# A change to a kernel

A Trainium2 kernel in raw Bass. Each change is traced through the code before it is run; then its result is given, and at the end why.

## The inputs

The reference program's inputs, by name, type and shape:

~~~text
x: float32 [3125, 256]
src: int32 [53125]
dst: int32 [53125]
L0_gnn_W_gcn: float32 [256, 256]
L0_gnn_b_gcn: float32 [256]
L0_gnn_W_V: float32 [256, 256]
L0_ffn_W_gat: float32 [256, 16]
L0_ffn_att_src: float32 [4, 4]
L0_ffn_att_dst: float32 [4, 4]
L0_ffn_b_gat: float32 [16]
L0_ffn_ln_gamma: float32 [16]
L0_ffn_ln_beta: float32 [16]
L0_ffn_W1: float32 [4, 256, 512]
L0_ffn_b1: float32 [4, 512]
L0_ffn_W2: float32 [4, 512, 256]
L0_ffn_b2: float32 [4, 256]
L0_ffn_edge_index: int32 [2, 32768]
L1_gnn_W1: float32 [256, 256]
L1_gnn_b1: float32 [256]
L1_gnn_W2: float32 [256, 256]
L1_gnn_att_src: float32 [256]
L1_gnn_att_dst: float32 [256]
L1_gnn_b2: float32 [256]
L1_ffn_Wr: float32 [256, 8]
L1_ffn_br: float32 [8]
L1_ffn_W1: float32 [8, 256, 256]
L1_ffn_b1: float32 [8, 256]
L1_ffn_g1: float32 [8, 256]
L1_ffn_be1: float32 [8, 256]
L1_ffn_m1: float32 [8, 256]
L1_ffn_v1: float32 [8, 256]
L1_ffn_W2: float32 [8, 256, 256]
L1_ffn_b2: float32 [8, 256]
L1_ffn_g2: float32 [8, 256]
L1_ffn_be2: float32 [8, 256]
L1_ffn_m2: float32 [8, 256]
L1_ffn_v2: float32 [8, 256]
L1_ffn_Wo: float32 [8, 256, 256]
L1_ffn_bo: float32 [8, 256]
L2_gnn_W0: float32 [256, 256]
L2_gnn_a_src0: float32 [4, 64]
L2_gnn_a_dst0: float32 [4, 64]
L2_gnn_b0: float32 [256]
L2_gnn_gamma0: float32 [256]
L2_gnn_beta0: float32 [256]
L2_gnn_W1: float32 [256, 256]
L2_gnn_a_src1: float32 [1, 256]
L2_gnn_a_dst1: float32 [1, 256]
L2_gnn_b1: float32 [256]
L2_ffn_gate_w: float32 [256, 8]
L2_ffn_gate_b: float32 [8]
L2_ffn_w1: float32 [8, 256, 1024]
L2_ffn_b1: float32 [8, 1024]
L2_ffn_w2: float32 [8, 1024, 256]
L2_ffn_b2: float32 [8, 256]
L3_gnn_W1: float32 [256, 256]
L3_gnn_b1: float32 [256]
L3_gnn_g1: float32 [256]
L3_gnn_be1: float32 [256]
L3_gnn_W2: float32 [256, 256]
L3_gnn_b2: float32 [256]
L3_gnn_g2: float32 [256]
L3_gnn_be2: float32 [256]
L3_gnn_W3: float32 [512, 256]
L3_gnn_b3: float32 [256]
L3_gnn_g3: float32 [256]
L3_gnn_be3: float32 [256]
L3_gnn_W4: float32 [256, 256]
L3_gnn_b4: float32 [256]
L3_gnn_g4: float32 [256]
L3_gnn_be4: float32 [256]
L3_gnn_W5: float32 [256, 256]
L3_gnn_b5: float32 [256]
L3_gnn_g5: float32 [256]
L3_gnn_be5: float32 [256]
L3_ffn_router_w1: float32 [256, 128]
L3_ffn_router_b1: float32 [128]
L3_ffn_router_w2: float32 [128, 6]
L3_ffn_router_b2: float32 [6]
L3_ffn_expert_w1: float32 [6, 256, 256]
L3_ffn_expert_b1: float32 [6, 256]
L3_ffn_expert_w2: float32 [6, 256, 256]
L3_ffn_expert_b2: float32 [6, 256]
L3_ffn_expert_w3: float32 [6, 256, 256]
L3_ffn_expert_b3: float32 [6, 256]
~~~

## The kernel

This version passes the check below. Parts that the changes do not touch are left out, as marked.

~~~python
from contextlib import ExitStack, contextmanager
import concourse.bass as bass
from concourse import mybir
F32 = mybir.dt.float32
I32 = mybir.dt.int32
U32 = mybir.dt.uint32
U8 = mybir.dt.uint8
BF16 = mybir.dt.bfloat16
ALU = mybir.AluOpType
ACT = mybir.ActivationFunctionType
AX = mybir.AxisListType.X
ds = bass.ds
P = 128
N = 3125
T = -(-N // P)
# ... lines 16 to 20 left out
T2 = N2 // P
G2 = 4
E1 = 53125
NCH1 = -(-E1 // P)
# ... lines 25 to 28 left out
ROUTED = 8 * 512
SEM0 = 150
@contextmanager
def stage(nc, name, *names):
    with ExitStack() as cx:
        sems = [cx.enter_context(nc.semaphore(f"{name}_{s}", num=SEM0 + i)) for i, s in enumerate(names)]
        with nc.Block() as block:
            yield (block, *sems)
# ... lines 37 to 44 left out
class Scope:
# ... lines 46 to 51 left out
    def sb(self, name, shape, dt=F32):
        return self.cx.enter_context(self.nc.sbuf_tensor(f"{self.tag}_{name}", shape, dt))
    def ps(self, name, shape, dt=F32):
        return self.cx.enter_context(self.nc.psum_tensor(f"{self.tag}_{name}", shape, dt))
# ... lines 56 to 59 left out
    return ap.rearrange("p (t o) -> p t o", o=1).to_broadcast([a, t, n])
def over_mid(ap, t):
    a, n = ap.shape
    return ap.rearrange("p (o n) -> p o n", o=1).to_broadcast([a, t, n])
class Order:
    def __init__(self, n_edges, n_pad, sorted_cols):
# ... lines 66 to 72 stand in the diff
        self.runs = s.sb(f"runs{w}", [P, 2, w // 2 + w])
        self.first = s.sb(f"first{w}", [P, w])
        self.same = s.sb(f"same{w}", [P, w])
        self.near = s.sb(f"near{w}", [P, w], I32)
        self.ends = s.sb(f"ends{w}", [P, 2])
# ... lines 78 to 90 stand in the diff
    far_key = float(1 << 24) - 2.0
    depth = w.bit_length() - 1
    def flat(b):
        return x[:, b, 1:w + 1]
    n_local = 2 * sum(range(1, depth + 1))
    def steps_before(m):
        return n_start + n_local + 2 * sum(i + depth for i in range(1, m))
    @block.tensor
    def _(pe):
        cur = (n_local // 2 + 1) % 2
        more(pe)
        if indeg is not None:
            for k in range(indeg.first):
                indeg.pe_sum(pe, "act", k, first=(k == 0))
        for m in range(1, 8):
            pe.wait_ge(step, steps_before(m))
            for b in range(nb):
                last = pe.matmul(pt[:, 0, b * P:(b + 1) * P], flat(cur)[:, b * P:(b + 1) * P], c.turn_signs[:, m - 1, :],
                                 start=True, stop=True)
            last.then_inc(turned, 1)
            cur = (cur + 1 + m) % 2
            pe.wait_ge(step, steps_before(m) + 2 * m)
            for b in range(nb):
                last = pe.transpose(pt[:, 1, b * P:(b + 1) * P], flat(cur)[:, b * P:(b + 1) * P], c.ident[:])
            last.then_inc(turned, 1)
            cur = (cur + 1 + depth) % 2
            if indeg is not None:
                for k in (2 * m - 2, 2 * m - 1)[0:1 if m == 7 else 2]:
                    indeg.pe_sum(pe, "dve", k)
                if m > 1:
                    indeg.pe_sum(pe, "act", indeg.first + m - 2)
        n = steps_before(8)
        pe.wait_ge(step, n + 2)
        pe.matmul(few[:, 0, 0:1], c.eye_rows[:, NP - 1:NP - 1 + P], o.ends[:, 0:1], start=True, stop=True)
        pe.matmul(few[:, 0, 1:2], c.eye_rows[:, NP + 1:NP + 1 + P], o.ends[:, 1:2], start=True, stop=True
                  ).then_inc(few_ps, 1)
        n += 2 + 2 + 3 + depth
        pe.wait_ge(step, n)
        pe.transpose(few[0:1, 1, 0:P], o.runs[:, depth % 2, w // 2 + w - 1:w // 2 + w], c.ident[:]).then_inc(few_ps, 1)
# ... lines 130 to 149 stand in the diff
        if indeg is not None:
            act.wait_ge(indeg.low_ready, 1)
            more(act)
            for k in range(indeg.first):
                indeg.act_low(act, k)
        for m in range(1, 8):
            act.wait_ge(turned, 2 * m - 1)
            act.activation(flat(1 - cur), pt[:, 0, 0:w], ACT.Copy).then_inc(copied, 1)
            cur = (cur + 1 + m) % 2
            act.wait_ge(turned, 2 * m)
            act.activation(flat(1 - cur), pt[:, 1, 0:w], ACT.Copy).then_inc(copied, 1)
# ... lines 161 to 168 stand in the diff
        def mark(ins):
            nonlocal n
            ins.then_inc(step, 1)
            n += 1
        def pairs(b, low, high):
            dve.wait_ge(step, n)
            mark(dve.tensor_tensor(low(flat(1 - b)), low(flat(b)), high(flat(b)), ALU.min))
            mark(dve.tensor_tensor(high(flat(1 - b)), low(flat(b)), high(flat(b)), ALU.max))
# ... lines 177 to 185 left out
        ready(dve)
        mark(dve.scalar_tensor_tensor(out=flat(0)[:, 0:o.given], in0=ids[0], scalar=float(o.n_pad), in1=ids[1], op0=ALU.mult,
# ... lines 188 to 208 left out
        for m in range(1, 8):
# ... lines 210 to 212 left out
            dve.wait_ge(copied, 2 * m - 1)
# ... lines 214 to 220 left out
            dve.wait_ge(copied, 2 * m)
# ... lines 222 to 227 left out
        dve.wait_ge(few_ps, 1)
# ... lines 229 to 237 left out
        for j in range(depth):
            d = 1 << j
            dve.wait_ge(step, n)
            mark(dve.tensor_tensor(o.runs[:, (j + 1) % 2, pad:], o.runs[:, j % 2, pad:], o.runs[:, j % 2, pad - d:pad + w - d],
                                   ALU.max))
        dve.wait_ge(few_ps, 2)
        mark(dve.tensor_copy(o.row[0:1, 0, 64:], few[0:1, 1, 0:P]))
        for j in range(7):
            d = 1 << j
            dve.wait_ge(step, n)
            mark(dve.tensor_tensor(o.row[0:1, (j + 1) % 2, 64:], o.row[0:1, j % 2, 64:], o.row[0:1, j % 2, 64 - d:64 + P - d],
                                   ALU.max))
        runs = o.runs[:, depth % 2, pad:]
        dve.wait_ge(few_ps, 3)
        mark(dve.tensor_copy(o.carry[:], few[:, 0, 2:3]))
        mark(dve.tensor_scalar(o.near[:], flat(cur), 1.0 / (o.n_pad + 1), 0.25, ALU.mult, ALU.add))
        dve.wait_ge(step, n)
        mark(dve.tensor_scalar(runs, runs, o.carry[:, 0:1], None, ALU.max))
        mark(dve.scalar_tensor_tensor(out=o.first[:], in0=o.near[:], scalar=float(o.n_pad + 1), in1=flat(cur), op0=ALU.mult,
                                      op1=ALU.is_equal))
        mark(dve.scalar_tensor_tensor(out=o.same[:], in0=o.same[:], scalar=float(1 << 24), in1=flat(cur), op0=ALU.mult,
                                      op1=ALU.add))
        dve.wait_ge(step, n)
# ... lines 261 to 269 stand in the diff
            dve.wait_ge(cells_ready, 2)
            mark(dve.tensor_scalar(o.near[:], key, 1.0 / o.n_pad, None, ALU.mult))
            dve.wait_ge(step, n)
            mark(dve.scalar_tensor_tensor(out=dst, in0=o.near[:], scalar=-float(o.n_pad), in1=key, op0=ALU.mult, op1=ALU.add))
            dve.wait_ge(step, n)
            mark(dve.tensor_scalar(flag, dst, 0.0, None, ALU.is_lt))
            dve.wait_ge(step, n)
            mark(dve.scalar_tensor_tensor(out=src, in0=flag, scalar=-1.0, in1=o.near[:], op0=ALU.mult, op1=ALU.add))
            mark(dve.scalar_tensor_tensor(out=dst, in0=flag, scalar=float(o.n_pad), in1=dst, op0=ALU.mult, op1=ALU.add))
            dve.wait_ge(step, n)
            mark(dve.scalar_tensor_tensor(out=o.same[:], in0=key, scalar=-1.0, in1=o.same[:], op0=ALU.mult, op1=ALU.add))
            mark(dve.scalar_tensor_tensor(out=dst, in0=dst, scalar=float(o.n_pad), in1=src, op0=ALU.mult, op1=ALU.add))
            dve.wait_ge(step, n)
# ... lines 283 to 295 stand in the diff
        for j in range(start, end):
# ... lines 297 to 305 stand in the diff
                pool.wait_ge(self.landed[k], 16 * sum(1 for j in range(self.n) if j // self.window % 2 == k))
def scatter_beside(block, beside):
    if beside is not None:
        @block.gpsimd
        def _(pool):
            scatter, start, end = beside
            scatter.run(pool, start, end)
class InDegrees:
    SLICE = 16
    def __init__(self, n_chunks):
        self.n_chunks = n_chunks
        self.slices = n_chunks // self.SLICE
        self.first = 6
        self.of_act = [*range(self.first)] + [self.first + 3 * m for m in range(7)]
# ... lines 320 to 341 left out
        for step in (
            lambda: dve.tensor_scalar(whole, dst, 1.0 / P, None, ALU.mult),
            lambda: dve.scalar_tensor_tensor(out=low, in0=whole, scalar=-float(P), in1=dst, op0=ALU.mult, op1=ALU.add),
            lambda: dve.tensor_scalar(high, low, 0.0, None, ALU.is_lt),
            lambda: dve.scalar_tensor_tensor(out=low, in0=high, scalar=float(P), in1=low, op0=ALU.mult, op1=ALU.add),
            lambda: dve.scalar_tensor_tensor(out=high, in0=high, scalar=-1.0, in1=whole, op0=ALU.mult, op1=ALU.add),
# ... lines 348 to 377 left out
    def pe_sum(self, pe, eng, k, first=False, last_one=False):
# ... lines 379 to 385 left out
def mask_and_degrees(nc, tag, table, nt, gt, far, ident, degree, beside=None):
    n_pad = nt * P
    ngr = -(-nt // 4)
    table2 = table[0:n_pad * n_pad, 0].rearrange("(r n) -> r n", n=n_pad)
    with Scope(nc, tag) as s:
        panel = s.sb("panel", [P, gt, nt, P])
        turned = s.sb("turned", [P, ngr, 4 * P])
        mask = s.sb("mask", [P, gt, n_pad], BF16)
        part = s.sb("part", [P, nt, ngr])
        pt = s.ps("pt", [P, ngr, 4 * P])
        with stage(nc, tag, *[f"panel_in{u}" for u in range(gt)], *[f"mask_out{u}" for u in range(gt)],
                   "panel_free", "turned_ps", "copied", "masked", "summed") as (block, *sems):
            panel_in, mask_out = sems[:gt], sems[gt:2 * gt]
            panel_free, turned_ps, copied, masked, summed = sems[2 * gt:]
# ... lines 400 to 405 left out
            def _(sp):
# ... lines 407 to 410 left out
                def store_mask(k, u):
                    sp.wait_ge(masked, (k * gt + u + 2) * ngr)
                    sp.dma_start(far[ds((k * gt + u) * P, P), :], mask[:, u, :]).then_inc(mask_out[u], 16)
# ... lines 414 to 425 left out
            def _(pe):
                pe.sem_inc(panel_free, gt)
                with pe.Fori(0, nt // gt) as k:
                    for u in range(gt):
                        j = k * gt + u
                        pe.wait_ge(panel_in[u], (k + 1) * 16)
                        for q in range(ngr):
                            pe.wait_ge(copied, j * ngr + q + 1)
# ... lines 434 to 440 left out
            def _(act):
                act.sem_inc(copied, ngr)
                act.sem_inc(masked, ngr)
                with act.Fori(0, nt // gt) as k:
                    for u in range(gt):
                        j = k * gt + u
                        for q in range(ngr):
# ... lines 448 to 450 left out
                            act.activation(turned[:, q, 0:n], pt[:, q, 0:n], ACT.Copy,
                                           accum_out=part[:, ds(j, 1), q]).then_inc(copied, 1)
            @block.vector
            def _(dve):
                with dve.Fori(0, nt // gt) as k:
                    for u in range(gt):
                        j = k * gt + u
                        dve.wait_ge(mask_out[u], (k + 1) * 16)
                        for q in range(ngr):
                            n = (min(4 * q + 4, nt) - 4 * q) * P
                            dve.wait_ge(copied, j * ngr + q + 1 + ngr)
                            dve.tensor_scalar(mask[:, u, 4 * q * P:4 * q * P + n], turned[:, q, 0:n], 0.5, FAR,
                                              ALU.is_lt, ALU.mult).then_inc(masked, 1)
                dve.wait_ge(copied, (nt + 1) * ngr)
                if degree is not None:
                    dve.tensor_reduce(degree[:, 0:nt], part[:], AX, ALU.add).then_inc(summed, 1)
def layernorm(nc, tag, c, x, xn, fm=None, unit=False, ahead=(), beside=None):
    with Scope(nc, tag) as s:
# ... lines 469 to 472 left out
        pt = s.ps("pt", [P, 4, KD, 2 * P])
        with stage(nc, tag, "stat", "agg", "eps", "root", "step", "done", "turned", "out") as (
# ... lines 475 to 480 left out
            if ahead:
                @block.sync
                def _(sp):
                    with nc.allow_non_contiguous_dma(reason="short vectors by columns"):
                        for i, pairs in enumerate(ahead):
                            for dst, src in pairs:
                                sp.dma_start(dst, src).then_inc(c.loaded[i], 16)
# ... lines 488 to 523 left out
def turn_tiles(pe, nm, pt, ident, turned, out, written=None):
    for i, t in enumerate(range(0, T, 2)):
# ... lines 526 to 533 left out
        last.then_inc(turned, 1)
def copy_turned(act, pt, fm, turned, out, bias=None, func=ACT.Identity):
    for i, t in enumerate(range(0, T, 2)):
        n = min(2, T - t)
        act.wait_ge(turned, i + 1)
# ... lines 539 to 545 left out
def turn(nc, tag, nm, fm, ident, bias=None, func=ACT.Identity):
    with Scope(nc, tag) as s:
        pt = s.ps("pt", [P, 4, KD, 2 * P])
# ... lines 549 to 575 left out
def product_fm(nc, tag, srcs, w, dst, func, bias, stats=None):
# ... lines 577 to 613 left out
def begin(nc, tag, c, i, *pairs):
    with stage(nc, tag) as (block,):
        @block.sync
        def _(sp):
            for dst, src in pairs:
                sp.dma_start(dst, src).then_inc(c.loaded[i], 16)
                c.n_loaded[i] += 16
def load(nc, tag, *pairs):
    with stage(nc, tag, "loaded") as (block, loaded):
        @block.sync
        def _(sp):
            with nc.allow_non_contiguous_dma(reason="short vectors by columns"):
                for dst, src in pairs:
                    sp.dma_start(dst, src).then_inc(loaded, 16)
            sp.wait_ge(loaded, 16 * len(pairs))
def aggregate(nc, tag, c, table, nt, gt, rhs, width, out, scale=None, plus=False, beside=None):
    n_pad = nt * P
    ng = nt // gt
    cols = gt * P
    table2 = table[0:n_pad * n_pad, 0].rearrange("(r n) -> r n", n=n_pad)
    with Scope(nc, tag) as s:
        counts = s.sb("counts", [P, gt, cols])
        acc = s.ps("acc", [P, gt, 512])
        with stage(nc, tag, *[f"counts_in{u}" for u in range(gt)], "counts_free", "sums_ready", "sums_free") as (block, *sems):
# ... lines 638 to 673 left out
            def _(dve):
                with dve.Fori(0, ng) as g:
                    dve.wait_ge(sums_ready, g + 1)
                    for j in range(gt):
                        if scale is None:
                            ins = dve.tensor_copy(out(g * gt + j, 0), acc[:, j, 0:width])
                        elif plus:
                            ins = dve.scalar_tensor_tensor(
# ... lines 682 to 687 left out
def score_rows(nc, tag, c, ec, heads, nt, src_rows, ed_parts, ones, es_rows):
# ... lines 689 to 693 left out
    with Scope(nc, tag) as s:
# ... lines 695 to 699 left out
        pt = s.ps("pt", [P, 4, 512])
        spread_ps = s.ps("spread", [P, 4, 512])
# ... lines 702 to 788 left out
        self.after, unit_of = {}, {}
        for sp in range(1, len(spans)):
# ... lines 791 to 794 left out
        self.before = {}
# ... lines 796 to 798 left out
def attend_heads(nc, tag, c, table, far, nt, heads, width, rhs, es_rows, ec, src_rows, ed_parts, out, eps, n_counts, lag,
                 ring):
    per = 2
    n_pad = nt * P
    table2 = table[0:n_pad * n_pad, 0].rearrange("(r n) -> r n", n=n_pad)
# ... lines 804 to 807 left out
    nb = nt
# ... lines 809 to 813 left out
        sp, t = divmod(b, nb)
        r, t0, m = spans[sp]
        return sp, t, r, t0, m * P
    with Scope(nc, tag) as s:
# ... lines 818 to 822 left out
        top = s.sb("top", [P, 3, per, 4])
# ... lines 824 to 833 left out
        with stage(nc, tag, *[f"counts_in{k}" for k in range(n_counts)], *[f"mask_in{k}" for k in range(n_mask)],
# ... lines 835 to 841 left out
            def _(sp_):
                for b in range(n_batches):
                    sp, t, r, t0, n = batch(b)
                    for k in looks.before.get(b, ()):
                        if k >= n_mask:
                            sp_.wait_ge(seen, (k - n_mask + 1) * per)
                        to = looks.all[k * per][0]
# ... lines 849 to 887 left out
            def _(pe):
# ... lines 889 to 907 left out
                for b in range(n_batches + lag):
# ... lines 909 to 929 left out
                    if b >= lag:
                        sp, t, r, t0, n = batch(b - lag)
                        for h in range(per):
# ... lines 933 to 936 left out
                            to = acc[32 * h:32 * h + width, h, 0:n] if slim else acc[0:width, h, 0:n]
# ... lines 938 to 989 left out
            def _(dve):
# ... lines 991 to 999 left out
                def finish(sp, k, part):
# ... lines 1001 to 1012 left out
                    else:
                        dve.wait_ge(fin, done + 2)
                        for h in range(nh):
                            last = dve.tensor_tensor(out(t0, m, r * per + k + h), sums[:, h, :, 0:f],
# ... lines 1017 to 1039 left out
def attend(nc, tag, c, table, far, nt, width, rhs, es_rows, ec, ones, out, eps, bias):
    n_pad = nt * P
    table2 = table[0:n_pad * n_pad, 0].rearrange("(r n) -> r n", n=n_pad)
# ... lines 1043 to 1048 left out
        sp, t = divmod(u, nt)
        return sp, t, spans[sp][1], spans[sp][2]
    with Scope(nc, tag) as s:
# ... lines 1052 to 1057 left out
        top = s.sb("top", [P, 3, 4])
# ... lines 1059 to 1067 left out
        spread_ps = s.ps("spread", [P, 2, 512])
        acc = s.ps("acc", [P, 4, 512])
        with stage(nc, tag, *[f"counts_in{k}" for k in range(n_counts)], *[f"mask_in{k}" for k in range(n_mask)],
# ... lines 1071 to 1076 left out
            def _(sp_):
                for u in range(n_units):
                    sp, t, t0, m = unit(u)
                    for k in looks.before.get(u, ()):
                        if k >= n_mask:
                            sp_.wait_ge(seen, k - n_mask + 1)
                        to = looks.all[k][0]
# ... lines 1084 to 1229 left out
def gat(nc, tag, c, fm, w, w_cols, a_src, a_dst, heads, table, far, nt, out, eps, tail=None, bias=None,
        es_given=None, n_counts=None, lag=None, ring=None):
    ch = w_cols // heads
    n_pad = nt * P
# ... lines 1234 to 1281 left out
def top2_gates(nc, tag, c, score, n, gate):
    with Scope(nc, tag) as s:
        prio = s.sb("prio", [P, n])
        top = s.sb("top", [P, T])
# ... lines 1286 to 1315 left out
def softmax(nc, tag, logit, n, bias):
    with Scope(nc, tag) as s:
        top = s.sb("top", [P, T])
        with stage(nc, tag, "step", "shifted", "expd") as (block, step, shifted, expd):
            @block.vector
            def _(dve):
# ... lines 1322 to 1324 left out
                dve.tensor_tensor(logit[:], logit[:], over_last(top[:], n), ALU.subtract).then_inc(shifted, 1)
# ... lines 1326 to 1333 left out
def turn_gates(nc, tag, c, gate, n, gate_fm):
    with Scope(nc, tag) as s:
        pt = s.ps("pt", [n, 4, 4 * P])
        with stage(nc, tag, "turned", "out") as (block, turned, out):
            quads = [(t, min(4, T - t)) for t in range(0, T, 4)]
            @block.tensor
            def _(pe):
                for i, (t, m) in enumerate(quads):
# ... lines 1342 to 1345 left out
                    last.then_inc(turned, 1)
            @block.vector
            def _(dve):
                for i, (t, m) in enumerate(quads):
                    dve.wait_ge(turned, i + 1)
                    dve.tensor_copy(gate_fm[:, t * P:(t + m) * P], pt[:, i % 4, 0:m * P]).then_inc(out, 1)
def experts(nc, tag, c, fm, x, gate, n_e, layers, last_w, last_bias, beside=None):
# ... lines 1353 to 1356 left out
    with Scope(nc, tag) as s:
# ... lines 1358 to 1362 left out
        py = s.ps("py", [P, 4, 512])
        nl = len(layers)
        with stage(nc, tag, "gate_in", "hid_ready", *[f"act{i}" for i in range(nl)], "y_ready", "y_free") as (
                block, *sems):
            gate_in, hid_ready = sems[:2]
            acted = sems[2:2 + nl]
            y_ready, y_free = sems[2 + nl:]
            order = [(0, 0)]
# ... lines 1371 to 1376 left out
            def wait_block(eng, g, nb):
                eng.wait_ge(hid_ready, g * nb_all + (nb_all + nb + 1))
            def wait_y(eng, g, ny):
                eng.wait_ge(y_ready, g * ny_all + (ny_all + ny + 1))
            def wait_acted(eng, g, nb):
                kind, e, m = parts[nb]
                mm = layers[kind][2]
                eng.wait_ge(acted[kind], g * (n_e * mm) + ((n_e * mm if nb >= 0 else 0) + e * mm + m + 1))
            def wait_unused(eng, g, kind, e):
                last, back = (e - nh[kind]) % n_e, e < nh[kind]
                if kind + 1 < nl:
                    wait_block(eng, g, parts.index((kind + 1, last, layers[kind + 1][2] - 1)) - (nb_all if back else 0))
                else:
                    wait_y(eng, g, G1 * (last + 2) - 1 - (ny_all if back else 0))
# ... lines 1391 to 1399 left out
            def _(pe):
# ... lines 1401 to 1405 left out
                with pe.Fori(0, T // G1) as g:
# ... lines 1407 to 1411 left out
                    nb, ny = 0, G1
                    for kind, e in order:
# ... lines 1414 to 1424 left out
                        if kind:
                            wait_acted(pe, g, parts.index((kind - 1, e, layers[kind - 1][2] - 1)))
                        for m in range(mm):
                            wait_acted(pe, g, nb - 2)
# ... lines 1429 to 1437 left out
            def _(act):
                with act.Fori(0, T // G1) as g:
                    for nb, (kind, e, m) in enumerate(parts):
                        _, _, mm, func, scale, bias = layers[kind]
                        if m == 0:
                            wait_unused(act, g, kind, e)
                        wait_block(act, g, nb)
                        act.activation(hid[kind][:, e % nh[kind], m, :].rearrange("p (j n) -> p j n", j=2),
                                       ph[:, nb % 2, :, 0:half], func, bias=bias[:, e, m:m + 1],
                                       scale=1.0 if scale is None else scale[:, e, m:m + 1]).then_inc(acted[kind], 1)
            @block.vector
            def _(dve):
                with dve.Fori(0, T // G1) as g:
                    ny = 0
                    for e in range(-1, n_e):
                        for tt in range(G1):
# ... lines 1454 to 1456 left out
                            if e < 0:
                                ins = dve.tensor_tensor(xt, py[:, ny % 4, 0:D], xt, ALU.add)
                            else:
                                ins = dve.scalar_tensor_tensor(
# ... lines 1461 to 1502 left out
def batchnorm_columns(nc, tag, fm, gamma, beta, scale, shift, given=None, relu=False):
    n = 500
    nb = -(-N // n)
    with Scope(nc, tag) as s:
        stats = s.sb("stats", [P, KD, nb, 6]) if given is None else given
        mv = s.sb("mv", [P, KD, 2])
        with stage(nc, tag, "stat", "eps", "root", "step", "scaled") as (block, stat, eps, root, step, scaled):
            @block.vector
            def _(dve):
# ... lines 1512 to 1515 left out
                if given is None:
                    dve.wait_ge(stat, KD * nb)
# ... lines 1518 to 1537 left out
    pass
def vec_cols(v):
    return v.rearrange("(m p) -> p m", p=P)
def build(nc, a, out):
    size1, size2 = NP * NP, N2 * N2
    table1 = nc.dram_tensor("table1", (size1, 1), F32, kind="Internal").ap()
# ... lines 1544 to 1549 stand in the diff
        c.routed = (nc.dram_tensor("routed_in", (ROUTED + NP, D), F32, kind="Internal").ap(),
                    nc.dram_tensor("routed_out", (ROUTED, D), F32, kind="Internal").ap())
        c.ident = top.sb("ident", [P, P])
        c.zero = top.sb("zero", [1, 512], BF16)
        degree = top.sb("degree", [P, T])
# ... lines 1555 to 1563 stand in the diff
        landed = [[top.cx.enter_context(nc.semaphore(f"edges{i}_landed{k}")) for k in range(2)] for i in (1, 2)]
        table_set = [top.cx.enter_context(nc.semaphore(f"table{i}_set")) for i in (1, 2)]
        far_set = top.cx.enter_context(nc.semaphore("far_set"))
        far_landed = [top.cx.enter_context(nc.semaphore(f"far_landed{k}")) for k in range(2)]
        c.loaded = [top.cx.enter_context(nc.semaphore(f"loaded{i}")) for i in range(2)]
        c.n_loaded = [0, 0]
        c.put_landed = top.cx.enter_context(nc.semaphore("put_landed"))
        c.get_landed = [top.cx.enter_context(nc.semaphore(f"get{g}_landed")) for g in range(T // G1)]
        first = Scope(nc, "first")
        xt0 = first.sb("xt", [P, KD, NP])
        w0 = first.sb("w", [P, 2, KD, D])
        gw = first.sb("gw", [P, KD, D])
# ... lines 1576 to 1587 stand in the diff
        ids = [counting.sb(f"ends{g + 1}", [P, 2, n], I32) for g, n in ((0, NCH1), (1, NCH2))]
        c.signs = counting.sb("signs", [P, 7, P])
        c.turn_signs = counting.sb("turn_signs", [P, 7, P])
        c.odd_signs = counting.sb("odd_signs", [P, P])
        c.places = counting.sb("places", [P, 512])
        c.places2 = counting.sb("places2", [P, 256])
        void = counting.sb("void", [P, NP], BF16)
        void_but_own = counting.sb("void_but_own", [P, P], BF16)
        indeg = InDegrees(NCH1)
# ... lines 1597 to 1603 stand in the diff
                              c.eye_rows[:, NP - t * P:NP - t * P + n_pad]).then_inc(table_set[g], 16)
        sorting = Scope(nc, "sorting1")
        order1.banks(sorting)
        indeg.banks(sorting)
        counted = ("low_ready", "high_made", "squared", "hot_dve", "hot_act", "used_dve", "used_act", "parted")
        with stage(nc, "start", "set", "signs_set", "pad", "xin", "ids_in", "eye", "clear", "void_set", *counted, *order) as (
# ... lines 1610 to 1615 stand in the diff
                pool.memset(c.zero[:], 0.0).then_inc(set_, 1)
                pool.memset(c.signs[:], 1.0).then_inc(set_, 1)
                pool.iota(indeg.lane[:, 0, :], pattern=[[1, P]], base=0, channel_multiplier=0,
                          allow_small_or_imprecise_dtypes=True).then_inc(clear, 1)
                pool.iota(indeg.lane[:, 1, :], pattern=[[-1, P]], base=0, channel_multiplier=0,
                          allow_small_or_imprecise_dtypes=True).then_inc(clear, 1)
                pool.wait_ge(set_, 3)
                pool.affine_select(out=c.ident[:], in_=c.ident[:], compare_op=ALU.not_equal, fill=1.0, base=0,
# ... lines 1624 to 1628 left out
                pool.tensor_tensor(c.odd_signs[:], c.ident[:], c.signs[:, 0, :], ALU.mult).then_inc(signs_set, 1)
# ... lines 1630 to 1633 left out
                for m in range(7):
                    pool.tensor_tensor(c.turn_signs[:, m, :], c.turn_signs[:, m, :] if m < 6 else c.signs[:, m, :],
                                       c.ident[:], ALU.mult).then_inc(signs_set, 1)
                pool.memset(c.eye_rows[:], 0.0).then_inc(eye, 1)
                for o in (order1, order2):
                    for b in range(2):
                        pool.memset(o.runs[:, b, 0:o.w // 2], 0.0).then_inc(clear, 1)
# ... lines 1641 to 1646 left out
                    pool.iota(places[:], pattern=[[1, n]], base=1, channel_multiplier=n,
                              allow_small_or_imprecise_dtypes=True).then_inc(clear, 1)
                pool.memset(nil[:], 0.0).then_inc(void_set, 1)
                pool.memset(void[:], FAR).then_inc(void_set, 1)
                pool.memset(void_but_own[:], FAR).then_inc(void_set, 1)
                pool.wait_ge(void_set, 3)
# ... lines 1653 to 1659 stand in the diff
                for g, ends in enumerate(((a["src"], a["dst"]), (a["L0_ffn_edge_index"][0, :], a["L0_ffn_edge_index"][1, :]))):
                    for i, end in enumerate(ends):
                        sp.dma_start(ids[g][:, i, :], end.rearrange("(p c) -> p c", p=P)).then_inc(ids_in if g == 0 else xin, 16)
                sp.dma_start(x[:, 0:full, :], a["x"][0:full * P, :].rearrange("(t p) d -> p t d", p=P)).then_inc(xin, 16)
                sp.wait_ge(eye, 2)
                set_table(sp, 0, table1, NP)
                for dst, src in ((w0[:, 0], a["L0_gnn_W_gcn"].rearrange("(k p) n -> p k n", p=P)),
                                 (w0[:, 1], a["L0_gnn_W_V"].rearrange("(k p) n -> p k n", p=P)),
                                 (bias0[:], across(a["L0_gnn_b_gcn"], D))):
                    sp.dma_start(dst, src).then_inc(xin, 16)
                sp.wait_ge(pad, 1)
# ... lines 1671 to 1676 stand in the diff
                        sp.dma_start(far1[rows, 0:t * P], void[:, 0:t * P]).then_inc(far_set, 16)
                    sp.dma_start(far1[rows, rows], void_but_own[:]).then_inc(far_set, 16)
                    if t + 1 < T:
                        sp.dma_start(far1[rows, (t + 1) * P:NP], void[:, (t + 1) * P:NP]).then_inc(far_set, 16)
                sp.wait_ge(xin, 16 * 7)
            def ready(dve):
                dve.wait_ge(ids_in, 32)
                dve.wait_ge(signs_set, 1)
            def more(eng):
                eng.wait_ge(signs_set, 14)
# ... lines 1687 to 1693 stand in the diff
        order2.banks(sorting)
        with stage(nc, "sort2", *order) as (block, *sems):
            def nothing(eng):
                pass
            sort_edges(nc, c, block, order2, (ids[1][:, 0, :], ids[1][:, 1, :]), sems, nothing, nothing, cell2, count2)
            @block.gpsimd
            def _(pool):
                scatter1.run(pool, at[-1], scatter1.n)
            @block.sync
            def _(sp):
                sp.wait_ge(table_set[1], 16 * T2)
                sp.wait_ge(far_set, 16 * n_far)
        sorting.__exit__(None, None, None)
        counting.__exit__(None, None, None)
        l0_gnn(nc, c, x, h0, z0, bias0, table1, dinv, scatter2)
        first.__exit__(None, None, None)
        for name, part in PARTS:
            part(nc, c, a, x, (table1, far1, table2, far2), dinv, (scatter2, scatter_far))
        with stage(nc, "end", "out") as (block, out_sem):
            @block.sync
            def _(sp):
                sp.dma_start(out[0:full * P, :].rearrange("(t p) d -> p t d", p=P), x[:, 0:full, :]).then_inc(out_sem, 16)
                sp.dma_start(out[full * P:N, :], x[0:rest, full, :]).then_inc(out_sem, 16)
                sp.wait_ge(out_sem, 32)
def l0_gnn_start(nc, c, x, xt, w, gw, h, z, degree, dinv, scatter, at):
# ... lines 1719 to 1743 left out
    with stage(nc, "dinv", "clamped", "root") as (block, clamped, root):
        @block.vector
        def _(dve):
            dve.tensor_scalar(dinv[:], degree[:], 1e-30, None, ALU.max).then_inc(clamped, 1)
# ... lines 1748 to 1764 left out
def l0_ffn(nc, c, a, x, tables, dinv, scatters):
    hd, ne = 4, 4
    with Scope(nc, "l0f") as s:
# ... lines 1768 to 1782 left out
        with Scope(nc, "l0fb") as q:
# ... lines 1784 to 1793 left out
            with stage(nc, "l0f_score", "step", "ready", "root") as (block, step, ready, root):
                @block.vector
                def _(dve):
# ... lines 1797 to 1804 left out
                    dve.tensor_scalar(v[:], v[:], 1.0 / n, 1e-5, ALU.mult, ALU.add).then_inc(ready, 1)
# ... lines 1806 to 1815 left out
                def _(act):
                    act.wait_ge(ready, 1)
# ... lines 1818 to 1846 left out
def l1_ffn(nc, c, a, x, tables, dinv, scatters):
    ne = 8
    f = "L1_ffn_"
    with Scope(nc, "l1f") as s:
# ... lines 1851 to 1868 left out
        with stage(nc, "l1f_bn", "step", "ready", "root") as (block, step, ready, root):
            @block.vector
            def _(dve):
                link = Link(dve, step)
                dve.tensor_scalar(vec[:, :, 4], vec[:, :, 4], 1e-3, None, ALU.add).then_inc(ready, 1)
# ... lines 1874 to 1880 left out
            def _(act):
                act.wait_ge(ready, 1)
# ... lines 1883 to 1885 left out
def l2_gnn(nc, c, a, x, tables, dinv, scatters):
    f = "L2_gnn_"
    with Scope(nc, "l2g") as s:
# ... lines 1889 to 1894 left out
        away = nc.dram_tensor("x_away", (P, T * D), F32, kind="Internal").ap()
# ... lines 1896 to 1907 left out
        with Scope(nc, "l2e") as q:
            low = q.sb("low", [P, KD, NP])
            with stage(nc, "l2g_elu", "step", "ready", "expd") as (block, step, ready, expd):
                @block.vector
                def _(dve):
                    for k in range(KD):
# ... lines 1914 to 1916 left out
                        dve.tensor_scalar(low[:, k, :], xt[:, k, :], 0.0, None, ALU.min).then_inc(ready, 1)
# ... lines 1918 to 1923 left out
                def _(act):
                    for k in range(KD):
                        act.wait_ge(ready, k + 1)
# ... lines 1927 to 2019 left out
def routed_experts(nc, tag, c, a, x, xn, put, get, factor, ne, room, fh):
# ... lines 2021 to 2025 left out
    with Scope(nc, tag) as s:
# ... lines 2027 to 2038 left out
        pt = s.ps("pt", [P, KD, room])
        ph = s.ps("ph", [P, 4, room])
        py = s.ps("py", [P, 2, 512])
        with stage(nc, tag, "nought_set", "b1_in", "w_in0", "w_in1", "rows_in0", "rows_in1", "res_out0",
# ... lines 2043 to 2086 left out
            def _(pool):
# ... lines 2088 to 2095 left out
                for t in range(T):
                    pool.indirect_dma_start(y[:, t, :], None, rows_out,
                                            bass.IndirectOffsetOnAxis(ap=get[:, t:t + 1], axis=0),
                                            bounds_check=ne * room - 1, oob_is_err=True
# ... lines 2100 to 2206 left out
def unturn(nc, tag, fm, nm, ident, add=False):
    with Scope(nc, tag) as s:
        pt = s.ps("pt", [P, 8, 512])
# ... lines 2210 to 2283 left out
~~~

## The check

Each version is built for the chip and then run in the instruction-level simulator with its race detector on. The run must end, and the outputs must be finite and agree with the reference within bounds. A version can fail by a data race, a semaphore race, a deadlock, NaN or inf, wrong values, a read of memory that it has not written, or a refusal by the build. The simulator fills memory that was never written with NaN and refuses most reads of bytes that still belong to an earlier tile.

## Change 1, to the kernel above

~~~diff
--- before.py
+++ after.py
@@ -66,7 +66,7 @@
         self.n_pad, self.w = n_pad, sorted_cols
         self.blocks = sorted_cols // P
         self.given = -(-n_edges // P)
-        self.full = -(-n_edges // sorted_cols)
+        self.full = self.given * P // sorted_cols
     def buffers(self, s):
         w = self.w
         self.x = s.sb(f"x{w}", [P, 2, w + 2])
@@ -78,13 +78,13 @@
         self.row = s.sb(f"row{w}", [1, 2, 64 + P])
         self.carry = s.sb(f"carry{w}", [P, 1])
         self.near_key = s.sb(f"near_key{w}", [P, w]) if w == 512 else None
+        self.staged = [s.sb(f"staged_{k}{w}", [P, w], dt) for k, dt in (("cell", U32), ("count", F32), ("far", U32))
+                       ] if w == 512 else None
     def banks(self, s):
         self.pt = s.ps(f"pt{self.w}", [P, 2, 512])
         self.few = s.ps(f"few{self.w}", [P, 2, 512])
-    def column(self, j):
-        return j % self.blocks, j // self.blocks
-def sort_edges(nc, c, block, o, ids, sems, ready, more, cell, count, indeg=None, degree=None, turned_cell=None):
-    step, turned, copied, few_ps, cells_ps, cells_ready = sems
+def sort_edges(nc, c, block, o, ids, sems, ready, more, cell, count, indeg=None, degree=None, far_cell=None, spread=None):
+    step, turned, copied, few_ps, cells_ready, away, cells_in = sems
     n_start = 4 if indeg is None else 5
     w, nb = o.w, o.blocks
     x, pt, few = o.x, o.pt, o.few
@@ -130,20 +130,8 @@
         n += 1 + 7
         pe.wait_ge(step, n)
         pe.matmul(few[:, 0, 2:3], o.row[0:1, 1, 63:63 + P], c.ident[0:1, 0:1], start=True, stop=True).then_inc(few_ps, 1)
-        n += 7
-        pe.wait_ge(step, n)
-        for b in range(nb):
-            pe.transpose(pt[:, 0, b * P:(b + 1) * P], o.same[:, b * P:(b + 1) * P], c.ident[:])
-        for b in range(nb):
-            last = pe.transpose(pt[:, 1, b * P:(b + 1) * P], o.first[:, b * P:(b + 1) * P], c.ident[:])
-        last.then_inc(cells_ps, 1)
         if indeg is not None:
             indeg.pe_sum(pe, "act", indeg.first + 6, last_one=True)
-            pe.wait_ge(step, steps_before(8) + (2 + 2 + 3 + depth) + (1 + 7) + 7 + 9)
-            pe.wait_ge(cells_ready, 2)
-            for b in range(nb):
-                last = pe.transpose(pt[:, 0, b * P:(b + 1) * P], o.near_key[:, b * P:(b + 1) * P], c.ident[:])
-            last.then_inc(cells_ps, 1)
     @block.scalar
     def _(act):
         cur = (n_local // 2 + 1) % 2
@@ -161,8 +149,16 @@
             cur = (cur + 1 + depth) % 2
             if indeg is not None:
                 indeg.act_low(act, indeg.first + m - 1)
-        act.wait_ge(cells_ps, 1)
-        act.activation(count[:].rearrange("p b n -> p (b n)"), pt[:, 1, 0:w], ACT.Copy).then_inc(cells_ready, 1)
+        if spread is not None:
+            pieces = ((0, cell, 1, 0), (1, count, 2, 0), (2, far_cell, 3, 2))
+            for some in (pieces[0:2], pieces[2:3]):
+                for i, _, made, _ in some:
+                    act.wait_ge(cells_ready, made)
+                    act.dma_start(spread[i].rearrange("(p c) -> p c", c=w), o.staged[i][0:o.full, :]).then_inc(away, 16)
+                act.wait_ge(away, 32 if some[0][0] == 0 else 48)
+                for i, to, _, _ in some:
+                    act.dma_start(to[:], spread[i].rearrange("(p c) -> p c", p=P)).then_inc(cells_in, 16)
+            act.wait_ge(cells_in, 48)
     @block.vector
     def _(dve):
         n = 0
@@ -261,9 +257,10 @@
         mark(dve.scalar_tensor_tensor(out=runs, in0=runs, scalar=-1.0, in1=c.places[:, 0:w] if nb == 4 else c.places2[:],
                                       op0=ALU.mult, op1=ALU.add))
         dve.wait_ge(step, n)
-        mark(dve.scalar_tensor_tensor(out=o.first[:], in0=runs, scalar=1.0, in1=o.first[:], op0=ALU.add, op1=ALU.add))
-        dve.wait_ge(cells_ps, 1)
-        dve.tensor_copy(cell[:].rearrange("p b n -> p (b n)"), pt[:, 0, 0:w]).then_inc(cells_ready, 1)
+        cell_to, count_to = (cell, count) if spread is None else o.staged[0:2]
+        dve.tensor_copy(cell_to[:], o.same[:]).then_inc(cells_ready, 1)
+        dve.scalar_tensor_tensor(out=count_to[:], in0=runs, scalar=1.0, in1=o.first[:], op0=ALU.add, op1=ALU.add
+                                 ).then_inc(cells_ready, 1)
         if indeg is not None:
             key, src, dst = flat(cur), runs, o.near_key[:]
             flag = o.first[:]
@@ -283,13 +280,13 @@
             mark(dve.tensor_tensor(dst, dst, o.same[:], ALU.add))
             dve.wait_ge(indeg.used["act"], len(indeg.of_act))
             mark(dve.tensor_scalar(degree[:, 0:T], indeg.sums[:, 0:T], 1.0, None, ALU.add))
-            dve.wait_ge(cells_ps, 2)
-            dve.tensor_copy(turned_cell[:].rearrange("p b n -> p (b n)"), pt[:, 0, 0:w]).then_inc(cells_ready, 1)
+            dve.wait_ge(step, n)
+            dve.tensor_copy(o.staged[2][:], dst).then_inc(cells_ready, 1)
 class Scatter:
     def __init__(self, o, table, cell, count, landed, clean, window, open_windows):
         self.o, self.table, self.cell, self.count, self.landed, self.clean = o, table, cell, count, landed, clean
         self.window, self.open = window, open_windows
-        self.n = o.blocks * o.full
+        self.n = o.given
     def run(self, pool, start, end):
         if start == 0:
             pool.wait_ge(*self.clean)
@@ -297,9 +294,8 @@
             k, i = divmod(j, self.window)
             if i == 0 and k >= self.open:
                 pool.wait_ge(self.landed[(k - self.open) % 2], 16 * self.window * ((k - self.open) // 2 + 1))
-            b, p = self.o.column(j)
-            pool.indirect_dma_start(self.table, bass.IndirectOffsetOnAxis(ap=self.cell[:, b, p:p + 1], axis=0),
-                                    self.count(b, p), None, bounds_check=self.o.n_pad * self.o.n_pad - 1,
+            pool.indirect_dma_start(self.table, bass.IndirectOffsetOnAxis(ap=self.cell[:, j:j + 1], axis=0),
+                                    self.count(j), None, bounds_check=self.o.n_pad * self.o.n_pad - 1,
                                     oob_is_err=False).then_inc(self.landed[k % 2], 16)
         if end == self.n:
             for k in range(2):
@@ -1544,6 +1540,8 @@
     table2 = nc.dram_tensor("table2", (size2, 1), F32, kind="Internal").ap()
     far1_cells = nc.dram_tensor("far1", (size1, 1), BF16, kind="Internal").ap()
     far1 = far1_cells[:, 0].rearrange("(r n) -> r n", n=NP)
+    spread = [nc.dram_tensor(f"spread_{k}", (NCH1 * P,), dt, kind="Internal").ap()
+              for k, dt in (("cell", U32), ("count", F32), ("far", U32))]
     far2 = nc.dram_tensor("far2", (N2, N2), BF16, kind="Internal").ap()
     with Scope(nc, "all") as top:
         c = Consts()
@@ -1555,9 +1553,9 @@
         dinv = top.sb("dinv", [P, T])
         x = top.sb("x", [P, T, D])
         order1, order2 = Order(E1, NP, 512), Order(E2, N2, 256)
-        far_cell = top.sb("far_cell", [P, order1.blocks, P], U32)
-        cell2 = top.sb("cell2", [P, order2.blocks, P], U32)
-        count2 = top.sb("count2", [P, order2.blocks, P])
+        far_cell = top.sb("far_cell", [P, order1.given], U32)
+        cell2 = top.sb("cell2", [P, order2.given], U32)
+        count2 = top.sb("count2", [P, order2.given])
         nil = top.sb("nil", [P, 1], BF16)
         full = N // P
         rest = N - full * P
@@ -1576,12 +1574,12 @@
         bias0 = first.sb("bias", [P, D])
         h0 = first.sb("h", [P, T, D])
         z0 = first.sb("z", [P, T, D])
-        cell1 = first.sb("cell1", [P, order1.blocks, P], U32)
-        count1 = first.sb("count1", [P, order1.blocks, P])
+        cell1 = first.sb("cell1", [P, order1.given], U32)
+        count1 = first.sb("count1", [P, order1.given])
         n_far = 3 * T - 2
-        scatter1 = Scatter(order1, table1, cell1, lambda b, p: count1[:, b, p:p + 1], landed[0], (table_set[0], 16 * T), 16, 2)
-        scatter2 = Scatter(order2, table2, cell2, lambda b, p: count2[:, b, p:p + 1], landed[1], (table_set[1], 16 * T2), 8, 1)
-        scatter_far = Scatter(order1, far1_cells, far_cell, lambda b, p: nil[:], far_landed, (far_set, 16 * n_far), 8, 1)
+        scatter1 = Scatter(order1, table1, cell1, lambda j: count1[:, j:j + 1], landed[0], (table_set[0], 16 * T), 16, 2)
+        scatter2 = Scatter(order2, table2, cell2, lambda j: count2[:, j:j + 1], landed[1], (table_set[1], 16 * T2), 8, 1)
+        scatter_far = Scatter(order1, far1_cells, far_cell, lambda j: nil[:], far_landed, (far_set, 16 * n_far), 8, 1)
         at = (12, 38, 66, 70, 100, 130)
         counting = Scope(nc, "counting")
         c.eye_rows = counting.sb("eye_rows", [P, 2 * NP])
@@ -1597,7 +1595,7 @@
         indeg.buffers(counting, h0[:], z0[:])
         order1.buffers(counting)
         order2.buffers(counting)
-        order = ("step", "turned", "copied", "few_ps", "cells_ps", "cells_ready")
+        order = ("step", "turned", "copied", "few_ps", "cells_ready", "away", "cells_in")
         def set_table(eng, g, table, n_pad):
             for t in range(n_pad // P):
                 eng.dma_start(table[0:n_pad * n_pad, 0].rearrange("(r n) -> r n", n=n_pad)[t * P:(t + 1) * P, :],
@@ -1610,6 +1608,7 @@
                 block, set_, signs_set, pad, xin, ids_in, eye, clear, void_set, *sems):
             indeg.bind(*sems[:len(counted)])
             sems = sems[len(counted):]
+            cells_in = sems[-1]
             @block.gpsimd
             def _(pool):
                 pool.memset(c.ident[:], 0.0).then_inc(set_, 1)
@@ -1653,7 +1652,7 @@
                 pool.affine_select(out=void_but_own[:], in_=void_but_own[:], compare_op=ALU.not_equal, fill=0.0, base=0,
                                    pattern=[[-1, P]], channel_multiplier=1).then_inc(void_set, 1)
                 pool.wait_ge(clear, 10)
-                pool.wait_ge(sems[5], 2)
+                pool.wait_ge(cells_in, 32)
                 scatter1.run(pool, 0, at[0])
             @block.sync
             def _(sp):
@@ -1671,6 +1670,7 @@
                 sp.dma_start(x[0:rest, full, :], a["x"][full * P:N, :]).then_inc(xin, 16)
                 set_table(sp, 1, table2, N2)
                 sp.wait_ge(void_set, 4)
+                sp.wait_ge(cells_in, 48)
                 for t in range(T):
                     rows = slice(t * P, (t + 1) * P)
                     if t:
@@ -1687,7 +1687,7 @@
                 eng.wait_ge(eye, 2)
                 eng.wait_ge(clear, 10)
             sort_edges(nc, c, block, order1, (ids[0][:, 0, :], ids[0][:, 1, :]), sems, ready, more, cell1, count1,
-                       indeg, degree, far_cell)
+                       indeg, degree, far_cell, spread)
         sorting.__exit__(None, None, None)
         l0_gnn_start(nc, c, x, xt0, w0, gw, h0, z0, degree, dinv, scatter1, at)
         sorting = Scope(nc, "sorting2")
~~~

### Trace

1. The diff, hunk by hunk.
   - `Order.full` becomes `given * P // sorted_cols`.
   - `Order.buffers` adds three `staged` tiles [128, 512], only where w == 512. `column` is removed.
   - `sort_edges` drops semaphore `cells_ps`, adds `away` and `cells_in`, and takes `spread`.
   - PE loses the transposes into `pt` and their waits.
   - ACT loses its `count` copy and gains six DMAs through DRAM.
   - DVE writes `cell_to`, `count_to` and `staged[2]`, and `cells_ready` is now incremented by DVE alone.
   - `Scatter` indexes `cell[:, j:j + 1]`, with `n = given`.
   - `build` adds DRAM `spread` and resizes the cell and count tiles to [P, given].
   - The start stage names `cells_in`: Pool waits for 32, and SP waits for 48 before the `far1` stores.

2. Counts. For order1, E1 = 53125 gives `given` = 416. The new `full` = 416 * 128 // 512 = 104, and the old one was ceil(53125 / 512) = 104. The old scatter count was 4 * 104 = 416, equal to the new `n`. One spread tensor holds 416 * 128 = 53248 words; `c=w` gives [104, 512] and `p=P` gives [128, 416]. Both match `staged[0:104, :]` and `cell1`, with U32, F32 and U32 on both sides. Rows 104 to 127 of the sorted square were not scattered before either. These shapes close.

3. Order2. Is `tensor_copy(cell_to[:], o.same[:])` of matching shape? `cell2` is [P, given2] and `o.same` is [P, 256]. The line that sets E2 is left out. The shapes agree only if given2 is 256.

4. DVE order. `cell_to` reads `o.same` and `count_to` reads `runs` and `o.first`, all after `dve.wait_ge(step, n)` following the marks that wrote them. Does the later use of `flag = o.first` and `src = runs` overwrite inputs too early? `dve.wait_ge(cells_ready, 2)` comes before those writes and covers both reads. The copy into `staged[2]` has a new `dve.wait_ge(step, n)` after the last writes of `dst`. One mark was removed (the old `o.first` sum). On DVE `n` is counted by `mark`, and the PE waits past that point, the old `+ 7` and `+ 7 + 9`, are removed with it. The PE constants that remain refer to earlier marks. Closed.

5. ACT, first piece pair. It waits `cells_ready` 1, then stores `staged[0]`; waits 2, then stores `staged[1]`; then `act.wait_ge(away, 32)`. `cells_ready` comes from DVE only and in order: 1 = cell, 2 = count, 3 = far. At that time only two DMAs can increment `away`, so 32 means both have landed. The read-backs of `spread[0]` and `spread[1]` therefore see complete data. The DMA page of the Trainium skill requires exactly such a completion wait between dependent DMAs. Closed. ACT is one of the HWDGE issuers, and neither direction casts, so the operands are legal.

6. ACT, second group. After issuing the two read-backs, each `.then_inc(cells_in, 16)`, ACT goes on to `act.wait_ge(cells_ready, 3)`, stores `staged[2]`, waits `away` 48, and issues the third read-back, again `.then_inc(cells_in, 16)`. The `away` wait at 48 is the total of three, so it is sound. Is there a wait for `cells_in` 32 before the third read-back? The only one on ACT is `act.wait_ge(cells_in, 48)`, after the loops.

7. Can something else order the third read-back after the first two? Its prerequisites are `cells_ready` 3 and `away` 48. `cells_ready` 3 comes from DVE after `cells_ready` 2, `step` and `indeg.used["act"]`; no printed DVE line waits on `cells_in`. `away` counts stores to DRAM, not read-backs. PE does not wait on it. Pool waits on it, but no printed line makes ACT or DVE wait for Pool after that point. All three read-backs may therefore be in flight together.

8. Consequence at Pool: `pool.wait_ge(cells_in, 32)` is meant to say that `cell1` and `count1` have landed. The values: cell +16, count +16, far +16. The value 32 can be met with `count1` still moving, by a mix of partial engine completions. Does queue order save it, as all three are issued from ACT? The DMA page states that completion is not FIFO per issuing engine, and warns that two in-flight DMAs sharing one semaphore let a partial count pass. It does not save it. In time the third is probably many instructions later, but no wait makes it so. Pool then runs `scatter1.run(pool, 0, at[0])`, which reads `cell1` and `count1`. This is a wait that different increments can meet.

9. SP: `sp.wait_ge(cells_in, 48)` is the full total and sound. Can it deadlock? It comes after both `set_table` calls, so `scatter1`'s wait on `table_set[0]` does not depend on it; `far_set` is waited on only in `sort2`. ACT's chain needs DVE, and DVE does not wait on `far_set` in the printed lines. No cycle appears.

10. Reuse. `staged` tiles are written once each and not rewritten. `act.wait_ge(cells_in, 48)` ends the stage before the `counting` scope is released, so no DMA outlives its tiles. In `sort2`, `spread` is None, so `away` and `cells_in` stay unused. The start stage now has 8 + 8 + 7 = 23 semaphores, numbers 150 to 172, within 256.

11. Space. `staged` adds 3 * 2048 = 6144 bytes per partition, and `far_cell`, `cell1` and `count1` each give back 384, so about 4992 are added for order1. D, KD and the `InDegrees` buffers are set in lines left out, so the total cannot be formed and a refusal for space stays possible.

12. Weighing. The fault that the printed lines show is the shared `cells_in`: an intermediate wait at 32 with a third, unordered incrementer. A detector of semaphore races should meet it in the start stage, whether or not the far piece really overtakes, because no edge orders its increment after the first two read-backs. The remaining risks are a build refusal over space or over given2. The forecast is a semaphore race on `cells_in`.

Verdict before the run: it fails with a semaphore race (chance of passing: 14 in 100).

### Result

The version failed with a semaphore race.

~~~text
SemaphoreRace: Activation (I-1111) increments semaphore 172:start_cells_in from 32 to 48 and is not ordered after Pool (I-105)'s wait for it >= 32, which can be met by Activation (I-1106) (incremented it to 16), Activation (I-1107) (incremented it to 32) and also by Activation (I-1107) (incremented it to 32) and this update: on hardware the wait may pass after either.
~~~

## Trying a fix

Steps 6 to 8 found it: Pool I-105 waits for 32 on semaphore 172, while Activation I-1111, the far read-back, is ordered after neither that wait nor I-1106 and I-1107. A repair can order I-1111 after both; a wait on ACT before it needs no new semaphore.

~~~diff
--- before.py
+++ after.py
@@ -157,4 +157,6 @@
                     act.dma_start(spread[i].rearrange("(p c) -> p c", c=w), o.staged[i][0:o.full, :]).then_inc(away, 16)
                 act.wait_ge(away, 32 if some[0][0] == 0 else 48)
+                if some[0][0] == 2:
+                    act.wait_ge(cells_in, 32)
                 for i, to, _, _ in some:
                     act.dma_start(to[:], spread[i].rearrange("(p c) -> p c", p=P)).then_inc(cells_in, 16)
~~~

ACT now issues the far read-back only once `cells_in` has reached 32, which only the cell and count read-backs can supply. Its increment to 48 follows both counted increments, so Pool's wait has one meaning. The wait cannot deadlock, because both read-backs are already issued and need nothing further. No tile or semaphore is added. What remains is a fault hidden behind this race, likely in `sort2` or in the order of the scattered cells, whose lines are partly left out. Chance of passing: 84 in 100.

The patched version passed the check.

The pass confirms that the wait for `cells_in` 32 before the third read-back orders its increment after both counted ones. The patch cures the fault; it was not run on a chip. It gives up the overlap of the far read-back with the first two, while the far store may still overlap them. A semaphore of the far piece's own would also serve, if the waits for `cells_in` 48 on SP and at the end of ACT were changed to match; left as they are, they could never be met. The hidden fault that the forecast called likely rested on left-out lines, and none appeared.

## Why change 1 failed

An increment that a wait did not count is safe if it is ordered after the wait, or after the increments that the wait counted. The message applies that rule. The first kernel had a third increment too, on `cells_ready`, while Pool waited for 2, but DVE's `dve.wait_ge(cells_ready, 2)` came before it. On a chip Pool could read `cell1` or `count1` before it had landed (not run).

The trace in hindsight. The forecast before the run of change 1 was right, and steps 6 to 8 decided it. Step 9 is false where it says "`far_set` is waited on only in `sort2`": `scatter_far` is built with `(far_set, 16 * n_far)` as its `clean`, and `run` does `pool.wait_ge(*self.clean)`. The conclusion drawn there is unharmed. Recounted and right: 416, 104, 53248, 23 semaphores with 172 as the last, and 4992 bytes.

Step 8's "probably many instructions later" is a guess. The patched version keeps the tiles of steps 3 and 11, so its pass settles the build doubts about shapes and space.

To carry over. When a change lets a further DMA increment a semaphore on which another engine waits for an intermediate total, check that this DMA is issued only after that total is known to be reached, or counts on its own semaphore.
